# A change to a kernel

A Trainium2 kernel in raw Bass. Each change is traced through the code before it is run; then its result is given, and at the end why.

## The inputs

From the reference program:

~~~python
kernel_name = 'mk_gnn_resnorm_d1_gnn_r8_8cd8c2'
_drawn_inputs = setup_inputs
def setup_inputs(seed: int=0):
    np.random.seed(seed)
    _w = jnp.asarray
    def _rec_inputs():
        import jax
        import jax.numpy as jnp
        _gk = jax.random.key(seed)
        x = -0.000202 + 1 * jax.random.normal(jax.random.fold_in(_gk, 1), (6250, 128), jnp.float32)
        _s = jax.random.randint(jax.random.fold_in(_gk, 2), (100000,), 0, 6250, jnp.int32)
        _d = jax.random.randint(jax.random.fold_in(_gk, 3), (100000,), 0, 6250, jnp.int32)
        _loop = jnp.arange(6250, dtype=jnp.int32)
        src = jnp.concatenate([_s, _d, _loop])
        dst = jnp.concatenate([_d, _s, _loop])
        _o = jnp.argsort(dst, stable=True)
        src = src[_o]
        dst = dst[_o]
        edge_attr_128 = -6.47781e-05 + 0.999943 * jax.random.normal(jax.random.fold_in(_gk, 11), (206250, 128), jnp.float32)
        return (x, src, dst, edge_attr_128)
    x, src, dst, edge_attr_128 = _rec_inputs()
    def _L0_gnn_setup():
        import jax, jax.numpy as jnp
        import numpy as np
        N_NODES = 6250
        N_EDGES = 200000
        F = 128
        UNITS = 128
        def leaky_relu2(x):
            return jnp.where(x > 0, x, 0.2 * x)
        def glorot(key, shape):
            lim = np.sqrt(6.0 / (shape[0] + shape[1]))
            return jax.random.uniform(key, shape, jnp.float32, -lim, lim)
        key = jax.random.key(seed)
        ks = jax.random.split(key, 8)
        node = jax.random.normal(ks[0], (N_NODES, F), jnp.float32)
        edge = jax.random.normal(ks[1], (N_EDGES, F), jnp.float32)
        edge_index = jax.random.randint(ks[2], (N_EDGES, 2), 0, N_NODES, jnp.int64)
        W_lin = glorot(ks[3], (F, UNITS))
        b_lin = jnp.zeros((UNITS,), jnp.float32)
        W_att = glorot(ks[4], (2 * F, UNITS))
        b_att = jnp.zeros((UNITS,), jnp.float32)
        w_alpha = glorot(ks[5], (UNITS, 1))
        return {'node': node, 'edge': edge, 'edge_index': edge_index, 'W_lin': W_lin, 'b_lin': b_lin, 'W_att': W_att, 'b_att': b_att, 'w_alpha': w_alpha}
    _L0_gnn_all = _L0_gnn_setup()
    _L0_gnn_in = {k: v for k, v in _L0_gnn_all.items() if k in ('W_lin', 'b_lin', 'W_att', 'b_att', 'w_alpha')}
    del _L0_gnn_all
    return {'x': x, 'src': src, 'dst': dst, 'edge_attr_128': edge_attr_128, 'L0_gnn_W_lin': _L0_gnn_in['W_lin'], 'L0_gnn_b_lin': _L0_gnn_in['b_lin'], 'L0_gnn_W_att': _L0_gnn_in['W_att'], 'L0_gnn_b_att': _L0_gnn_in['b_att'], 'L0_gnn_w_alpha': _L0_gnn_in['w_alpha']}
def setup_inputs(seed=0):
    import zlib
    import numpy as np
    out = dict(_drawn_inputs(seed))
    spreads = {'L0_gnn_b_lin': (0.0, 0.1), 'L0_gnn_b_att': (0.0, 0.8)}
    factors = {}
    for name, (base, spread) in spreads.items():
        noise = np.random.default_rng([zlib.crc32(name.encode()), seed]).standard_normal(out[name].shape)
        drawn = base * np.exp(spread * noise) if base else spread * noise
        out[name] = jnp.asarray(drawn.astype(out[name].dtype))
    for name, factor in factors.items():
        out[name] = (out[name] * factor).astype(out[name].dtype)
    return out
~~~

## The kernel

This version passes the check below. Parts that the changes do not touch are left out, as marked.

~~~python
from contextlib import ExitStack
import concourse.bass as bass
from concourse import mybir
F32 = mybir.dt.float32
BF16 = mybir.dt.bfloat16
I32 = mybir.dt.int32
ALU = mybir.AluOpType
ACT = mybir.ActivationFunctionType
AX_X = mybir.AxisListType.X
P = 128
BIG = float(2.0 ** 100)
LOW = float(2.0 ** 90)
EPS = 1e-5
SLOPE = 0.2
def gnn_kernel(nc, x, src, dst, w_lin, b_lin, w_att, b_att, w_alpha, out):
    N, F = x.shape
    E = src.shape[0]
    NB = -(-N // P)
    TAIL = N - (NB - 1) * P
    C = 4
    CHUNK = C * P
    PER = 4
    UNIT = P
    U = 8
    R = 2 * F + 1
    ONES = 2 * F
    W = 512
# ... lines 28 to 34 stand in the diff
    PC = PROWS * W // P
    PAD_ROW = NB * P
    SENDER_BITS = 13
    BLOCK_BITS = SENDER_BITS + UNIT_BITS
    MARK = 1 << 30
# ... lines 40 to 46 stand in the diff
    FULL_ROWS = P - LEFT_ROWS
    FROM = [0] + [W * P + n * FULL_ROWS * W for n in range(OPEN)]
    E_L = E - FROM[OPEN]
    ROWS_L, REST_L = E_L // W, E_L % W
    LEFT_AT = [None] + [FULL_ROWS] * (OPEN - 1) + [ROWS_L + 1]
    PADS_FROM = LEFT_AT[OPEN] + LEFT_ROWS
    NL = -(-((E_L + LEFT * UNIT + PAD_PLACES) // UNIT) // PER)
    NCHS = [NO] * OPEN + [NL]
    BEGIN = [NO * s for s in range(SETS)]
# ... lines 56 to 79 stand in the diff
    ROWS_EACH = 8
    ROW_CHUNKS = -(-UNIT // ROWS_EACH)
    RING_S = 2
    COUNTS_S = 4
# ... lines 84 to 91 stand in the diff
    run_ends = [None] + [run_ends_of(s) for s in range(1, SETS)]
    SORT_FROM, SORTED_AT = [None, 1], [None]
# ... lines 94 to 112 stand in the diff
    TOTALS_AT = SORT_FROM[OPEN] + PREPARING + COUNTING + 1
    RAW_AT, LAST_AT, COUNT_AT = 12, 20, 23
    entry_at = {BEGIN[s] + 2: s for s in range(OPEN)}
# ... lines 116 to 118 left out
    GROUP = KEPT // GROUPS
# ... lines 120 to 125 left out
    come = [0] * NCH
    for k in range(NCH):
        come[k] = (come[k - U] if k >= U else 0) + 16 * len(units_by_pool[k])
# ... lines 129 to 138 stand in the diff
        if k in boundary_at:
            for kind in ("group", "lows", "old"):
                s = boundary_at[k]
# ... lines 142 to 150 stand in the diff
    sorted_dram = [nc.dram_tensor(f"windows{s}", [WINDOWS, UNIT], F32, kind="Internal").ap() for s in range(OPEN)]
    lanes_dram = [nc.dram_tensor(f"lane_list{s}", [P * W], BF16, kind="Internal").ap() for s in range(SETS)]
    with ExitStack() as ctx:
        def sb(name, shape, dt):
            return ctx.enter_context(nc.sbuf_tensor(name, shape, dt))
        def psum(name, shape, dt):
            return ctx.enter_context(nc.psum_tensor(name, shape, dt))
        def sem(name):
            return ctx.enter_context(nc.semaphore(name))
        identf = sb("identf", [P, P], F32)
        identb = sb("identb", [P, P], BF16)
# ... lines 162 to 168 stand in the diff
        bit_i = sb("bit_i", [P, 1], I32)
# ... lines 170 to 180 left out
        single_at = sb("single_at", [P, 2, UNIT], I32)
        single_rows = sb("single_rows", [P, RING_S, R], F32)
        keys_i = sb("keys", [P, 2, W], I32)
        keys = keys_i[:].bitcast(F32)
        rows_of = sb("rows_of", [P, W], F32)
# ... lines 186 to 189 left out
        senders = sb("senders", [P, 2, W], I32)
        blocks = sb("blocks", [P, KEPT], I32)
# ... lines 192 to 206 stand in the diff
        is_last = sb("is_last", [P, GROUPS], F32)
# ... lines 208 to 214 left out
        counting = sb("counting", [P, W], BF16)
# ... lines 216 to 222 stand in the diff
        block_i = sb("block_i", [P, NB + 1], I32)
        block_f = sb("block_f", [P, NB + 1], F32)
# ... lines 225 to 241 left out
        packed = sb("packed", [1, NCH], I32)
        lanes_all = sb("lanes_all", [P, LANE_RING, CHUNK], BF16)
# ... lines 244 to 250 stand in the diff
        sloped = sb("sloped", [P, 2, CHUNK], F32)
# ... lines 252 to 264 left out
        turned_ps = psum("turned_ps", [P, 4 * CHUNK], F32)
        aside = turned_ps[:, 0:CHUNK]
        weights_ps = turned_ps[:, CHUNK:2 * CHUNK]
# ... lines 268 to 273 left out
        columns_i = columns[:].bitcast(I32)
        senders_of = senders[:].rearrange("q s (c n) -> q s n c", n=P)
# ... lines 276 to 278 left out
        filled = sem("filled")
        emptied = sem("emptied")
        consts = sem("consts")
        consts_v = sem("consts_v")
# ... lines 283 to 292 left out
        counted = sem("counted")
# ... lines 294 to 299 left out
        compared = [sem(f"compared{s}") for s in range(SETS)]
        run_done = [sem(f"run_done{s}") for s in range(SETS)]
        turned = sem("turned")
        turn_out = sem("turn_out")
# ... lines 304 to 309 stand in the diff
        firsts_in = [sem(f"firsts_in{s}") for s in range(OPEN)]
        lanes_made = sem("lanes_made")
        lanes_ready = sem("lanes_ready")
        lanes_stored = [sem(f"lanes_stored{s}") for s in range(SETS)]
        lanes_in = [sem(f"lanes_in{r}") for r in range(LANE_RING)]
        unpacked = sem("unpacked")
        blocks_ready = sem("blocks_ready")
# ... lines 317 to 329 left out
        qv_stored = [sem("qv_stored0"), sem("qv_stored1")]
# ... lines 331 to 337 stand in the diff
        gathered = [sem(f"gathered{r}") for r in range(U)]
# ... lines 339 to 351 left out
        high_sums_done = sem("high_sums_done")
# ... lines 353 to 363 left out
        stored = sem("stored")
# ... lines 365 to 371 stand in the diff
        LAST_V = 4
        assert BATCHES[-1][1] * BY == NB
# ... lines 374 to 389 left out
        def place(k):
            s = min(k // NO, OPEN)
            return s, k - BEGIN[s]
        block = ctx.enter_context(nc.Block())
        @block.sync
        def _(sp):
# ... lines 396 to 474 left out
            def fetch_rows(k):
# ... lines 476 to 478 left out
                s, row = place(single_of[n])
                first = k % ROW_CHUNKS * ROWS_EACH
                if first == 0:
# ... lines 482 to 493 stand in the diff
            for k in range(NCH):
# ... lines 495 to 510 left out
        def _(pool):
            g = nc.gpsimd
            g.iota(block_i[:], pattern=[[1, NB + 1]], base=0, channel_multiplier=0).then_inc(consts, 1)
# ... lines 514 to 525 stand in the diff
            pool.wait_ge(bias_split, 1)
            for at in (low, high):
                g.tensor_tensor(bias_f[at, :], bias_f[at, :], bias_parts[at, :], ALU.subtract).then_inc(bias_split, 1)
# ... lines 529 to 541 left out
            def scatter(s):
# ... lines 543 to 545 left out
                for c in range(PER):
# ... lines 547 to 549 left out
                    ).then_inc(scattered, 16)
            scatter(0)
            pool.wait_ge(qv_stored[0], 16 * (PAIRS - PAIRS // 2))
# ... lines 553 to 566 stand in the diff
                    scatter(scatter_at[k])
                gather(k)
        @block.scalar
        def _(act):
# ... lines 571 to 602 left out
                copy_part(g, 2)
# ... lines 604 to 625 stand in the diff
                act.wait_ge(aside_ps, aside_no[name])
                a.activation(out, ps, ACT.Copy, **more).then_inc(aside_out, 1)
# ... lines 628 to 651 stand in the diff
                    act.wait_ge(leaky_ready, k - 1)
                a.activation(sloped[:, k % 2, :], hidden_ps[:, k % 2, :], ACT.Copy, scale=SLOPE).then_inc(sloped_ready, 1)
# ... lines 654 to 668 left out
            def copy_weights(k):
                act.wait_ge(weights_done, k + 1)
# ... lines 671 to 678 stand in the diff
                slope(k)
# ... lines 680 to 686 stand in the diff
                if k + 4 < NCH:
                    slope(k + 4)
                if k + 1 < NCH:
# ... lines 690 to 707 stand in the diff
                    aside_copy(("totals", OPEN), sign_sums[:], aside[:, 0:NB + 1])
                if k in absent_at:
                    aside_copy(("absent", absent_at[k]), absent[:], aside[0:NB, 0:1], scale=-1.0, bias=1.0)
# ... lines 711 to 742 left out
                                 bias=offset[:, b:b + 1]).then_inc(normed_a, 1)
# ... lines 744 to 750 stand in the diff
            pe.wait_ge(x_in, 32)
# ... lines 752 to 768 left out
            def lessen_p(g, part):
                pe.wait_ge(part_ready, 3 * g + part + 1)
                if part == 0:
                    pe.wait_ge(qv_ready, g + 1)
                for n in range(min(2, NB - 2 * g)):
                    at = (2 * g + n) * F
                    mm = t.matmul(pair_ps[g % 2][:, n, 0:F], minusb[:], p_parts[part][:, at:at + F], start=False,
# ... lines 776 to 792 stand in the diff
                        pe.wait_ge(turn_out, 2 * run + h - 1)
                    for at in range(0, PIECE, P):
                        mm = t.transpose(turned_ps[:, h * CHUNK + at:h * CHUNK + at + P],
                                         keys[:, ends_in[run], h * PIECE + at:h * PIECE + at + P], identf[:])
                    mm.then_inc(turned, 1)
                for g in TABLE_BEHIND.get(run, []):
                    table_pair(g)
            def aside_free(name):
# ... lines 801 to 816 stand in the diff
                for c in range(C):
# ... lines 818 to 824 stand in the diff
            def hidden(k, of):
# ... lines 826 to 894 left out
            def besides(k):
                if k in turn_at:
# ... lines 897 to 901 left out
                    for c in range(C):
                        mm = t.transpose(aside[:, c * P:(c + 1) * P], keys[:, ends_in[run], c * P:(c + 1) * P], identf[:])
# ... lines 904 to 915 stand in the diff
                    s = absent_at[k]
# ... lines 917 to 943 left out
        def _(dve):
            v = nc.vector
            v.memset(bias_f[:], 0.0).then_inc(filled, 1)
            v.memset(x_sb[:, NB - 1, :], 0.0).then_inc(filled, 1)
            v.memset(identf[:], 0.0).then_inc(filled, 1)
# ... lines 949 to 955 stand in the diff
            v.memset(qv_out[:, :, :, ONES:R], 1.0).then_inc(filled, 1)
            v.memset(peaks[:, 0:1], 0.5 * BIG).then_inc(filled, 1)
            dve.wait_ge(consts, 4)
            v.tensor_copy(part_f[:], part_i[:]).then_inc(consts_v, 1)
            v.tensor_copy(window_no[:], window_i[:]).then_inc(consts_v, 1)
            v.tensor_scalar(thresholds[:], block_i[:], -1.0, 0.5, ALU.mult, ALU.add).then_inc(consts_v, 1)
            v.tensor_scalar(bit_i[:], part_i[:], 1, None, ALU.bitwise_and).then_inc(consts_v, 1)
            v.tensor_copy(block_f[:], block_i[:]).then_inc(consts_v, 1)
# ... lines 964 to 970 stand in the diff
            v.tensor_scalar(pad_up[:], pad_col[:], -2.0, float(W - 1), ALU.mult, ALU.add).then_inc(pad_steps, 1)
            v.tensor_scalar(pad_turn[:], pad_row_bit[:], -1.0, 1.0, ALU.mult, ALU.add).then_inc(pad_steps, 1)
            v.tensor_scalar(pad_sign[:], pad_row_bit[:], 2.0, -1.0, ALU.mult, ALU.add).then_inc(pad_steps, 1)
# ... lines 974 to 1006 left out
            def compare_mirrored(src, dst, half):
                ins, outs = [x.rearrange("p (m t d) -> p m t d", t=2, d=half) for x in (src, dst)]
                a, b = ins[:, :, 0, :], ins[:, :, 1, ::-1]
# ... lines 1010 to 1038 stand in the diff
                if s < OPEN:
                    dve.wait_ge(kept_in[s], 16)
                    v.tensor_scalar(bits[0:NO, :], kept_i[0:NO, :], SENDER_BITS, P - 1, ALU.arith_shift_right,
                                    ALU.bitwise_and).then_inc(lanes_made, 1)
# ... lines 1043 to 1051 left out
                else:
# ... lines 1053 to 1057 left out
                    v.tensor_scalar(lane_rows[:], kept_i[:], float(PAD_ROW), float(P), ALU.is_ge, ALU.mult).then_inc(lanes_made, 1)
                    dve.wait_ge(lanes_made, s + 3)
                    v.tensor_tensor(lane_rows[:], lane_rows[:], bits[:], ALU.add).then_inc(lanes_ready, 1)
                    dve.wait_ge(*fetched_in(max(n for k, n in single_no.items() if place(k)[0] == s - 2)))
# ... lines 1062 to 1086 stand in the diff
                for n in (2, 1, 0):
# ... lines 1088 to 1132 left out
            def count_left():
                dve.wait_ge(counts_in, 16)
                v.tensor_scalar(left[:], left[:], BLOCK_BITS, 63, ALU.arith_shift_right, ALU.bitwise_and).then_inc(counted, 1)
# ... lines 1136 to 1150 stand in the diff
                    yield
            def padding():
                dve.wait_ge(aside_out, aside_no["totals", OPEN])
# ... lines 1154 to 1185 left out
            def sort_in_loop(s):
# ... lines 1187 to 1202 left out
                for n, (phase, stage) in enumerate(stages):
# ... lines 1204 to 1206 left out
                    step_of(keys[sorting, now, :], keys[sorting, 1 - now, :], 1 << stage).then_inc(compared[s], 1)
                    done, now = done + 1, 1 - now
                    if n % 2:
# ... lines 1210 to 1223 stand in the diff
                        if run == 0 and n == 0:
                            last = compare_mirrored(src, dst, PIECE)
                        elif run % 2 == 0:
                            last = compare(src, dst, W >> (n + 1))
                        elif n >= phase - LOCAL:
                            last = compare(src, dst, W >> (n - (phase - LOCAL) + 1))
                        else:
                            last = compare(src, dst, 1 << (phase - LOCAL - 1 - n))
                        now = 1 - now
                        if n < stages - 1:
                            last.then_inc(compared[s], 1)
# ... lines 1235 to 1241 stand in the diff
            pack_keys(0, slice(0, P))
            dve.wait_ge(consts_v, 6)
# ... lines 1244 to 1253 left out
            def within(now, done, mirrored=False):
# ... lines 1255 to 1259 left out
                for n in range(small + LEAD):
                    for h, stage in ((0, n), (1, n - LEAD)):
                        if 0 <= stage < small:
# ... lines 1263 to 1268 left out
                            if not end:
                                done += 1
# ... lines 1271 to 1277 stand in the diff
                if run % 2:
                    stages = phase - LOCAL
                    for h in (0, 1):
                        side = [keys[:, n, h * PIECE:(h + 1) * PIECE] for n in (now, 1 - now)]
                        dve.wait_ge(turn_out, 2 * (run - 1) + h + 1)
                        for n in range(stages):
                            if n:
                                dve.wait_ge(compared[0], done)
                            end = n == stages - 1
                            compare(side[n % 2], side[1 - n % 2], 1 << (stages - 1 - n)).then_inc(
# ... lines 1288 to 1295 stand in the diff
                                dve.wait_ge(compared[0], done)
                            end = stage == UNIT_BITS
                            compare(keys[:, now, :], keys[:, 1 - now, :], 1 << stage).then_inc(
                                run_done[0] if end else compared[0], 1)
                            now, done = 1 - now, done if end else done + 1
# ... lines 1301 to 1309 stand in the diff
            dve.wait_ge(blk_packed, 4)
# ... lines 1311 to 1369 left out
            def besides(k):
                nonlocal sorting_now, steps
                for s in range(1, SETS):
                    if k == SORT_FROM[s]:
                        sorting_now, steps = sort_in_loop(s), 0
                    if SORT_FROM[s] <= k <= SORTED_AT[s]:
                        next(sorting_now)
                        steps += 1
# ... lines 1378 to 1384 stand in the diff
                    find_senders(senders_at[k])
# ... lines 1386 to 1475 left out
~~~

## The check

Each version is built for the chip and then run in the instruction-level simulator with its race detector on. The run must end, and the outputs must be finite and agree with the reference within bounds. A version can fail by a data race, a semaphore race, a deadlock, NaN or inf, wrong values, a read of memory that it has not written, or a refusal by the build. The simulator fills memory that was never written with NaN and refuses most reads of bytes that still belong to an earlier tile.

## Change 1, to the kernel above

~~~diff
--- before.py
+++ after.py
@@ -28,7 +28,6 @@
     PIECE = W // 2
     LOCAL = W.bit_length() - 1
     PHASES = LOCAL + P.bit_length() - 1
-    RUNS = 2 * (PHASES - LOCAL)
     UNIT_BITS = UNIT.bit_length() - 1
     PAD_PLACES = NB * (UNIT - 1)
     PROWS = -(-PAD_PLACES // W)
@@ -40,7 +39,8 @@
     OPEN = 3
     SETS = OPEN + 1
     WINDOWS = W * P // UNIT
-    LEFT = NB - 1
+    HALVES = 2
+    LEFT = HALVES * (NB - 1)
     KEPT = WINDOWS - LEFT
     NO = KEPT // PER
     LEFT_ROWS = LEFT * UNIT // W
@@ -56,24 +56,29 @@
     NCH = sum(NCHS)
     EACH_LEFT = LEFT * UNIT // P
     assert F == P and KEPT == NO * PER and LEFT * UNIT == LEFT_ROWS * W and NO <= P and NB <= 50
-    assert 0 < REST_L and PADS_FROM % 2 == 1 and PADS_FROM < 64 < PADS_FROM + PROWS <= P
+    assert 0 < REST_L and PADS_FROM % 2 == 1 and 64 < PADS_FROM < 96 and PADS_FROM + PROWS <= P
     assert PAD_ROW % P == 0 and PAD_ROW + P <= 1 << SENDER_BITS and W == CHUNK
+    def phases_of(s):
+        return PHASES if s == OPEN else PHASES - HALVES.bit_length() + 1
+    def runs_of(s):
+        return 2 * (phases_of(s) - LOCAL)
     def phase_of(run):
         return LOCAL + (run + 1) // 2
-    def stages_of(run):
+    def stages_of(s, run):
         stages = LOCAL if run % 2 == 0 else (run + 1) // 2
-        if run == RUNS - 1:
+        if run == runs_of(s) - 1:
             stages += LOCAL - UNIT_BITS
         return stages
     starts_in, ends_in, now = [], [], 0
-    for run in range(RUNS):
+    for run in range(runs_of(OPEN)):
         starts_in.append(now)
-        now = (now + (LOCAL * (LOCAL + 1) // 2 if run == 0 else stages_of(run))) % 2
+        now = (now + (LOCAL * (LOCAL + 1) // 2 if run == 0 else stages_of(OPEN, run))) % 2
         ends_in.append(now)
         now = 1 - now
-    PAD_AT, SORTED = ends_in[0], ends_in[-1]
+    PAD_AT = ends_in[0]
+    SORTED = [(starts_in[runs_of(s) - 1] + stages_of(s, runs_of(s) - 1)) % 2 for s in range(SETS)]
     PREPARING = 3
-    COUNTING = 6
+    COUNTING = 11
     PADDING = 10
     GAP = 1
     LANE_RING = 4
@@ -84,8 +89,8 @@
     def run_ends_of(s):
         step = PREPARING + LOCAL * (LOCAL - 1) // 4 + (COUNTING + PADDING if s == OPEN else 0)
         ends = []
-        for run in range(RUNS):
-            step += -(-stages_of(run) // 2)
+        for run in range(runs_of(s)):
+            step += -(-stages_of(s, run) // 2)
             ends.append(step - 1)
             step += GAP
         return ends
@@ -94,19 +99,19 @@
     for s in range(1, SETS):
         SORTED_AT.append(SORT_FROM[s] + run_ends[s][-1])
         SORT_FROM.append(SORTED_AT[s] + 14)
-    turn_at = {SORT_FROM[s] + run_ends[s][run] + 1: (s, run) for s in range(1, SETS) for run in range(RUNS - 1)}
+    turn_at = {SORT_FROM[s] + run_ends[s][run] + 1: (s, run) for s in range(1, SETS) for run in range(runs_of(s) - 1)}
     rows_at = {SORTED_AT[s] + 1: s for s in range(1, SETS)}
     windows_at = {SORTED_AT[s] + 2: s for s in range(1, OPEN)}
-    before_at = {SORTED_AT[s] + 3: s for s in range(1, OPEN)}
-    places_at = {SORTED_AT[s] + 4: s for s in range(1, OPEN)}
+    order_at = {SORTED_AT[s] + 3: s for s in range(1, OPEN)}
+    places_at = {SORTED_AT[s] + 4 + n: (s, n) for s in range(1, OPEN) for n in (0, 1)}
     edges_at = {SORTED_AT[s] + 12: s + 1 for s in range(1, OPEN)}
-    scatter_at = {SORTED_AT[s] + 13: s for s in range(1, OPEN)}
-    read_at = {SORTED_AT[s] + 17: s for s in range(1, OPEN)}
+    scatter_at = {SORTED_AT[s] + 14: s for s in range(1, OPEN)}
+    read_at = {SORTED_AT[s] + 18: s for s in range(1, OPEN)}
     left_at = {SORT_FROM[s] + 6: s for s in range(1, SETS)}
-    cols_at = {SORTED_AT[s] + 13: s for s in range(1, OPEN)}
-    lanes_at = {SORTED_AT[s] + (12 if s < OPEN else 3): s for s in range(1, SETS)}
-    store_at = {SORTED_AT[s] + (20 if s < OPEN else 11): s for s in range(1, SETS)}
-    senders_at = {SORTED_AT[s] + (15 if s < OPEN else 4): s for s in range(1, SETS)}
+    cols_at = {SORTED_AT[s] + 14: s for s in range(1, OPEN)}
+    lanes_at = {SORTED_AT[s] + (13 if s < OPEN else 3): s for s in range(1, SETS)}
+    store_at = {SORTED_AT[s] + (21 if s < OPEN else 11): s for s in range(1, SETS)}
+    senders_at = {SORTED_AT[s] + (16 if s < OPEN else 4): s for s in range(1, SETS)}
     blocks_at = {at + 1: s for at, s in senders_at.items()}
     EMPTY_AT = SORTED_AT[OPEN - 1] + 3
     PADS_AT = SORT_FROM[OPEN] + PREPARING + COUNTING + LOCAL * (LOCAL - 1) // 4 + PADDING - 1
@@ -129,10 +134,10 @@
     assert all(at + U + 2 < BEGIN[s] for at, s in senders_at.items())
     assert all(at < BEGIN[s + 1] - 4 for at, s in group_at.items() for s in [s[0]])
     aside_no = {}
-    for name in (("rows", 0), ("before", 0), ("cols", 0)):
+    for name in (("rows", 0), ("order", 0), ("cols", 0)):
         aside_no[name] = len(aside_no) + 1
     for k in range(NCH):
-        for kind, at in (("turn", turn_at), ("rows", rows_at), ("before", before_at), ("cols", cols_at),
+        for kind, at in (("turn", turn_at), ("rows", rows_at), ("order", order_at), ("cols", cols_at),
                          ("totals", {TOTALS_AT: OPEN}), ("absent", absent_at), ("group", group_at)):
             if k in at:
                 aside_no[(kind, at[k])] = len(aside_no) + 1
@@ -142,9 +147,9 @@
                 aside_no[(kind, (s, GROUPS - 1) if kind == "group" else s)] = len(aside_no) + 1
     QUADS = -(-NB // 4)
     PAIRS = -(-NB // 2)
-    TABLE_BEFORE = [0, 1, 2, 3, 4, 5, 6, 7]
-    TABLE_BEHIND = {1: [8, 9], 3: [10, 11], 5: [12, 13], 6: [14], 7: [15, 16], 8: [17], 9: [18, 19], 10: [20], 11: [21, 22], 12: [23]}
-    TABLE_LAST = [24]
+    TABLE_BEFORE = [0, 1, 2, 3, 4, 5, 6]
+    TABLE_BEHIND = {1: [7, 8], 3: [9, 10], 5: [11, 12], 6: [13], 7: [14, 15], 8: [16], 9: [17, 18], 10: [19, 20]}
+    TABLE_LAST = [21, 22, 23, 24]
     table = nc.dram_tensor("qv_table", [(NB + 1) * P, R], F32, kind="Internal").ap()
     flat_table = table.rearrange("n r -> (n r)")
     pads_dram = nc.dram_tensor("pads", [P, PC], F32, kind="Internal").ap()
@@ -162,7 +167,6 @@
         minusb = sb("minusb", [P, P], BF16)
         onesb = sb("onesb", [P, P], BF16)
         other = sb("other", [P, P], BF16)
-        earlier = sb("earlier", [P, P], F32)
         part_f = sb("part_f", [P, 1], F32)
         onesf = sb("onesf", [P, P], F32)
         part_i = sb("part_i", [P, 1], I32)
@@ -192,15 +196,14 @@
         limits = sb("limits", [P, 2, PER], F32)
         limit_blocks = sb("limit_blocks", [P, 2, PER], I32)
         mixed_up = sb("mixed_up", [P, PER], F32)
-        mixed_sum = sb("mixed_sum", [P, PER], F32)
-        mixed_before = sb("mixed_before", [P, PER], F32)
-        mixed_place = sb("mixed_place", [P, PER], F32)
-        before = sb("before", [P, 1], F32)
-        unmoved = sb("unmoved", [P, PER], F32)
+        rank_block = sb("rank_block", [P, PER], F32)
+        rank = sb("rank", [P, PER], F32)
+        ranks = sb("ranks", [P, PER * P], F32)
+        lower = sb("lower", [P, 2, PER * P], BF16)
+        place_f = sb("place_f", [P, PER], F32)
         place_i = sb("place_i", [P, PER], I32)
         window_i = sb("window_i", [P, PER], I32)
         window_no = sb("window_no", [P, PER], F32)
-        window_up = sb("window_up", [P, PER], F32)
         firsts = sb("firsts", [P, 2, GROUPS], I32)
         first_blocks = sb("first_blocks", [P, 2, GROUPS], I32)
         first_f = sb("first_f", [P, GROUPS], F32)
@@ -216,7 +219,7 @@
         signs = sb("signs", [P, NB + 1], F32)
         left = sb("left", [P, EACH_LEFT], I32)
         left_f = sb("left_f", [P, EACH_LEFT], F32)
-        reached = sb("reached", [P, 10, EACH_LEFT], F32)
+        reached = sb("reached", [P, 5, EACH_LEFT], F32)
         left_counts = sb("left_counts", [P, 50], F32)
         all_signs = sb("all_signs", [P, NB + 1], F32)
         thresholds = sb("thresholds", [P, NB + 1], F32)
@@ -244,7 +247,6 @@
         fresh = sb("fresh", [P, NCH * 2 * PER], BF16)
         peaks = sb("peaks", [P, 2 + 2 * KEPT], F32)
         lows = sb("lows", [P, 2 * KEPT], F32)
-        index = sb("index", [P, U, C], I32)
         rows = sb("rows", [P, U, C, R], F32)
         onehotT = sb("onehotT", [P, 4, CHUNK], BF16)
         leaky = sb("leaky", [P, 2, CHUNK], F32)
@@ -304,6 +306,7 @@
         aside_ps = sem("aside_ps")
         aside_out = sem("aside_out")
         windowed = sem("windowed")
+        ranked = sem("ranked")
         placed = sem("placed")
         scattered = sem("scattered")
         kept_in = [sem(f"kept_in{s}") for s in range(OPEN)]
@@ -331,7 +334,6 @@
         pad_rows_ready = sem("pad_rows_ready")
         pad_rows_stored = sem("pad_rows_stored")
         w_cols_ready = sem("w_cols_ready")
-        indexed = sem("indexed")
         single_found = sem("single_found")
         single_ready = sem("single_ready")
         fetched = [sem(f"fetched{n}") for n in range(COUNTS_S)]
@@ -365,7 +367,7 @@
         SLICES = 7
         BY = NB // SLICES
         LEAD = 2
-        FILLS = 12
+        FILLS = 11
         X_STEP = 4
         assert SLICES * BY == NB
         BATCHES = [(0, 3), (3, 5), (5, 6), (6, 7)]
@@ -482,12 +484,12 @@
                     sp.wait_ge(single_ready, s + 1)
                     if n >= RING_S:
                         sp.wait_ge(high_sums_done, single_of[n - RING_S] + 1)
-                for r in range(first, min(first + ROWS_EACH, UNIT), 4):
+                for r in range(first, min(first + ROWS_EACH, UNIT), 8):
                     starts = nc.values_load_multi_w_load_instructions(
-                        single_at[row:row + 1, s % 2, r:r + 4], engines=(mybir.EngineType.SP,), min_val=0,
+                        single_at[row:row + 1, s % 2, r:r + 8], engines=(mybir.EngineType.SP,), min_val=0,
                         max_val=(PAD_ROW + P - 1) * R,
                         skip_runtime_bounds_check_because="they are rows of the table, times the length of a row")[1]
-                    for i in range(4):
+                    for i in range(8):
                         sp.dma_start(single_rows[r + i:r + i + 1, n % RING_S, :],
                                      flat_table[bass.ds(starts[i], R)].rearrange("(a r) -> a r", a=1)
                                      ).then_inc(fetched_in(n)[0], 16)
@@ -514,12 +516,10 @@
             g.iota(part_i[:], pattern=[[0, 1]], base=0, channel_multiplier=1).then_inc(consts, 1)
             g.iota(pad_i[:], pattern=[[1, PC]], base=0, channel_multiplier=PC).then_inc(consts, 1)
             g.iota(window_i[:], pattern=[[1, PER]], base=0, channel_multiplier=PER).then_inc(consts, 1)
-            pool.wait_ge(filled, 7)
+            pool.wait_ge(filled, 6)
             for t, one in ((identf, 1.0), (identb, 1.0), (minusb, -1.0), (other, 0.0)):
                 g.affine_select(out=t[:], in_=t[:], compare_op=ALU.not_equal, fill=one, base=0,
                                 pattern=[[-1, P]], channel_multiplier=1).then_inc(consts, 1)
-            g.affine_select(out=earlier[:], in_=earlier[:], compare_op=ALU.is_gt, fill=0.0, base=0,
-                            pattern=[[1, P]], channel_multiplier=-1).then_inc(consts, 1)
             pool.wait_ge(weights_in, 11 * 16)
             low, high = slice(32, 64), slice(64, 96)
             g.tensor_copy(bias_parts[:], bias_f[:]).then_inc(bias_split, 1)
@@ -553,14 +553,16 @@
             pool.wait_ge(qv_stored[1], 16 * (PAIRS // 2))
             pool.wait_ge(pad_rows_stored, 16)
             def gather(k):
-                pool.wait_ge(indexed, k + 1)
+                s, n = place(k)
+                if n == 0:
+                    pool.wait_ge(unpacked, s + 1)
                 if k >= U:
                     pool.wait_ge(high_sums_done, k - U + 1)
                 pool.nop(nofuse=True)
                 for c in units_by_pool[k]:
                     g.indirect_dma_start(
                         out=rows[:, k % U, c, :], out_offset=None, in_=table,
-                        in_offset=bass.IndirectOffsetOnAxis(ap=index[:, k % U, c:c + 1], axis=0),
+                        in_offset=bass.IndirectOffsetOnAxis(ap=senders[:, s % 2, c * P + n:c * P + n + 1], axis=0),
                     ).then_inc(gathered[k % U], 16)
             for k in range(NCH):
                 if k in scatter_at:
@@ -604,22 +606,22 @@
             copy_xT(0)
             for g in TABLE_BEFORE:
                 table_pair(g)
-            def piece_out(run, from_ps, to_keys):
+            def piece_out(s, run, from_ps, to_keys):
                 phase = phase_of(run)
                 if run % 2:
                     return a.activation(to_keys, from_ps, ACT.Identity)
-                last = phase + 1 == PHASES
+                last = phase + 1 == phases_of(s)
                 turn = dict(t=2 if last else 4, q=1 << (phase - LOCAL))
                 ins = from_ps.rearrange("p (g t q) -> p g t q", **turn)
                 outs = to_keys.rearrange("p (g t q) -> p g t q", **turn)
                 same, other_way = (slice(0, 1), slice(1, 2)) if last else (slice(0, 4, 3), slice(1, 3))
                 a.activation(outs[:, :, same, :], ins[:, :, same, :], ACT.Identity)
                 return a.activation(outs[:, :, other_way, :], ins[:, :, other_way, :], ACT.Identity, scale=-1.0)
-            for run in range(RUNS - 1):
+            for run in range(runs_of(0) - 1):
                 for h in (0, 1):
                     act.wait_ge(turned, 2 * run + h + 1)
                     at = slice(h * PIECE, (h + 1) * PIECE)
-                    piece_out(run, turned_ps[:, h * CHUNK:h * CHUNK + PIECE], keys[:, 1 - ends_in[run], at]).then_inc(turn_out, 1)
+                    piece_out(0, run, turned_ps[:, h * CHUNK:h * CHUNK + PIECE], keys[:, 1 - ends_in[run], at]).then_inc(turn_out, 1)
                 for g in TABLE_BEHIND.get(run, []):
                     table_pair(g)
             def aside_copy(name, out, ps, **more):
@@ -628,24 +630,16 @@
             def rows_out(s):
                 if s:
                     act.wait_ge(scattered, 64 * min(s, OPEN))
-                aside_copy(("rows", s), rows_of[:], aside)
-            def before_out(s):
-                aside_copy(("before", s), before[:], aside[:, 0:1])
+                    aside_copy(("rows", s), rows_of[:], aside)
+                else:
+                    act.wait_ge(turned, 2 * (runs_of(0) - 1) + 1)
+                    a.activation(rows_of[:], weights_ps, ACT.Copy).then_inc(aside_out, 1)
             def columns_out(s):
                 aside_copy(("cols", s), columns[:].rearrange("p (c n) -> p c n", n=P)[:, :, 0:NO],
                            aside.rearrange("p (c n) -> p c n", n=P)[:, :, 0:NO])
             rows_out(0)
-            before_out(0)
             for g in TABLE_LAST:
                 table_pair(g)
-            columns_out(0)
-            def stage_index(k):
-                s, n = place(k)
-                if k >= U:
-                    act.wait_ge(gathered[k % U], come[k - U])
-                if n == 0:
-                    act.wait_ge(unpacked, s + 1)
-                a.activation(index[:, k % U, :], senders_of[:, s % 2, n, :], ACT.Copy).then_inc(indexed, 1)
             def slope(k):
                 act.wait_ge(hidden_done, k + 1)
                 if k >= 2:
@@ -671,8 +665,6 @@
                 if k >= 2:
                     act.wait_ge(high_sums_done, k - 1)
                 a.activation(weights[:, k % 2, :], weights_ps, ACT.Copy).then_inc(weights_ready, 1)
-            for k in range(U):
-                stage_index(k)
             for k in range(4):
                 if k >= 2:
                     weigh(k - 2)
@@ -680,7 +672,6 @@
                 if k >= 2:
                     lessen(k - 2)
             copy_weights(0)
-            stage_index(U)
             def step(k):
                 if k + 2 < NCH:
                     weigh(k + 2)
@@ -690,18 +681,14 @@
                     copy_weights(k + 1)
                 if k + 2 < NCH:
                     lessen(k + 2)
-                if k + U + 1 < NCH:
-                    stage_index(k + U + 1)
                 besides(k)
             def besides(k):
                 if k in turn_at:
                     s, run = turn_at[k]
                     act.wait_ge(aside_ps, aside_no["turn", (s, run)])
-                    piece_out(run, aside, keys[:, 1 - ends_in[run], :]).then_inc(aside_out, 1)
+                    piece_out(s, run, aside, keys[:, 1 - ends_in[run], :]).then_inc(aside_out, 1)
                 if k in rows_at:
                     rows_out(rows_at[k])
-                if k in before_at:
-                    before_out(before_at[k])
                 if k in cols_at:
                     columns_out(cols_at[k])
                 if k == TOTALS_AT:
@@ -744,7 +731,7 @@
         @block.tensor
         def _(pe):
             t = nc.tensor
-            pe.wait_ge(consts, 9)
+            pe.wait_ge(consts, 8)
             pe.wait_ge(filled, FILLS)
             pe.wait_ge(weights_in, 11 * 16)
             pe.wait_ge(bias_split, 7)
@@ -776,17 +763,17 @@
                                   stop=(part == 1), skip_group_check=True)
                 mm.then_inc(p_less, 1)
             def table_pair(g):
+                lessen_p(g, 0)
                 if g % 2 == 0 and g // 2 + 1 < QUADS:
                     turn_x(g // 2 + 1)
                 if g + 1 < PAIRS:
                     project(g + 1)
-                lessen_p(g, 0)
                 lessen_p(g, 1)
             turn_x(0)
             project(0)
             for g in TABLE_BEFORE:
                 table_pair(g)
-            for run in range(RUNS - 1):
+            for run in range(runs_of(0) - 1):
                 for h in (0, 1):
                     pe.wait_ge(run_done[0], 2 * run + h + 1)
                     if run:
@@ -801,16 +788,20 @@
                 pe.wait_ge(aside_out, aside_no[name] - 1)
             def turn_rows(s):
                 if s == 0:
-                    pe.wait_ge(turn_out, 2 * (RUNS - 1))
-                pe.wait_ge(run_done[s], 2 * RUNS + 1 if s == 0 else RUNS)
+                    pe.wait_ge(turn_out, 2 * (runs_of(s) - 1))
+                pe.wait_ge(run_done[s], 2 * runs_of(s) + 1 if s == 0 else runs_of(s))
                 aside_free(("rows", s))
                 for c in range(C):
-                    mm = t.transpose(aside[:, c * P:(c + 1) * P], keys[:, SORTED, c * P:(c + 1) * P], identf[:])
+                    mm = t.transpose(aside[:, c * P:(c + 1) * P], keys[:, SORTED[s], c * P:(c + 1) * P], identf[:])
                 mm.then_inc(aside_ps, 1)
-            def count_before(s):
-                pe.wait_ge(windowed, 8 * s + 5)
-                aside_free(("before", s))
-                t.matmul(aside[:, 0:1], earlier[:], mixed_sum[:, PER - 1:PER], start=True, stop=True).then_inc(aside_ps, 1)
+                if s == 0:
+                    for c in range(C):
+                        mm = t.transpose(weights_ps[:, c * P:(c + 1) * P], keys[:, SORTED[s], c * P:(c + 1) * P], identf[:])
+                    mm.then_inc(turned, 1)
+            def spread_ranks(s):
+                pe.wait_ge(windowed, 7 * s + 7)
+                aside_free(("order", s))
+                t.matmul(aside, onesf[:], ranks[:], start=True, stop=True).then_inc(aside_ps, 1)
             def turn_kept(s):
                 pe.wait_ge(kept_in[s], 16)
                 aside_free(("cols", s))
@@ -818,7 +809,7 @@
                     mm = t.transpose(aside[:, c * P:c * P + NO], kept[0:NO, c * P:(c + 1) * P], identf[0:NO, 0:NO])
                 mm.then_inc(aside_ps, 1)
             turn_rows(0)
-            count_before(0)
+            spread_ranks(0)
             for g in TABLE_LAST:
                 table_pair(g)
             turn_kept(0)
@@ -904,12 +895,12 @@
                     mm.then_inc(aside_ps, 1)
                 if k in rows_at:
                     turn_rows(rows_at[k])
-                if k in before_at:
-                    count_before(before_at[k])
+                if k in order_at:
+                    spread_ranks(order_at[k])
                 if k in cols_at:
                     turn_kept(cols_at[k])
                 if k == TOTALS_AT:
-                    pe.wait_ge(counted, 2 + 2 * 5 + 1)
+                    pe.wait_ge(counted, 2 + 2 * 10 + 1)
                     aside_free(("totals", OPEN))
                     t.matmul(aside[:, 0:NB + 1], onesf[:], all_signs[:], start=True, stop=True).then_inc(aside_ps, 1)
                 if k in absent_at:
@@ -949,7 +940,6 @@
             v.memset(identb[:], 0.0).then_inc(filled, 1)
             v.memset(minusb[:], 0.0).then_inc(filled, 1)
             v.memset(other[:], -BIG).then_inc(filled, 1)
-            v.memset(earlier[:], 1.0).then_inc(filled, 1)
             v.memset(onesf[:], 1.0).then_inc(filled, 1)
             v.memset(onesb[:], 1.0).then_inc(filled, 1)
             v.memset(pad_rows[:], 0.0).then_inc(filled, 1)
@@ -964,7 +954,6 @@
             v.memset(signs[:, 0:1], float(W)).then_inc(signed, 1)
             dve.wait_ge(consts_v, 4)
             v.tensor_scalar(row_sign[:], bit_i[:], -2.0, 1.0, ALU.mult, ALU.add).then_inc(consts_v, 1)
-            v.tensor_scalar(window_up[:], window_no[:], -1.0, float(WINDOWS - 1), ALU.mult, ALU.add).then_inc(consts_v, 1)
             v.tensor_scalar(pad_row_bit[:], pad_i[:], LOCAL, 1, ALU.arith_shift_right, ALU.bitwise_and).then_inc(pad_steps, 1)
             v.tensor_scalar(pad_col[:], pad_i[:], W - 1, None, ALU.bitwise_and).then_inc(pad_steps, 1)
             dve.wait_ge(pad_steps, 2)
@@ -1010,29 +999,39 @@
                 v.tensor_tensor(outs[:, :, 0, :], a, b, ALU.min)
                 return v.tensor_tensor(outs[:, :, 1, :], a, b, ALU.max)
             def find_windows(s):
-                n = 8 * s
-                dve.wait_ge(aside_out, aside_no["rows", s])
-                windows = rows_of[:].rearrange("p (c e) -> p c e", c=PER)
+                n = 7 * s
+                dve.wait_ge(aside_ps if s == 0 else aside_out, aside_no["rows", s])
+                windows = (aside if s == 0 else rows_of[:]).rearrange("p (c e) -> p c e", c=PER)
                 v.tensor_reduce(limits[:, 0, :], windows, AX_X, ALU.max).then_inc(windowed, 1)
                 v.tensor_reduce(limits[:, 1, :], windows, AX_X, ALU.min).then_inc(windowed, 1)
                 dve.wait_ge(windowed, n + 2)
-                v.tensor_scalar(limit_blocks[:], limits[:].bitcast(I32), BLOCK_BITS, None, ALU.arith_shift_right).then_inc(windowed, 1)
+                v.tensor_scalar(limit_blocks[:], limits[:].bitcast(I32), BLOCK_BITS, 63, ALU.arith_shift_right,
+                                ALU.bitwise_and).then_inc(windowed, 1)
                 dve.wait_ge(windowed, n + 3)
                 v.tensor_tensor(mixed_up[:], limit_blocks[:, 0, :], limit_blocks[:, 1, :], ALU.not_equal).then_inc(windowed, 1)
                 dve.wait_ge(windowed, n + 4)
-                v.tensor_tensor_scan(mixed_sum[:], mixed_up[:], mixed_up[:], 0.0, ALU.add, ALU.max).then_inc(windowed, 1)
+                v.scalar_tensor_tensor(out=rank_block[:], in0=mixed_up[:], scalar=64.0, in1=limit_blocks[:, 0, :],
+                                       op0=ALU.mult, op1=ALU.max).then_inc(windowed, 1)
                 dve.wait_ge(windowed, n + 5)
-                v.tensor_tensor(mixed_before[:], mixed_sum[:], mixed_up[:], ALU.subtract).then_inc(windowed, 1)
-                v.tensor_tensor(unmoved[:], mixed_up[:], window_up[:], ALU.mult).then_inc(windowed, 1)
-            def find_places(s):
-                dve.wait_ge(aside_out, aside_no["before", s])
-                dve.wait_ge(windowed, 8 * s + 7)
-                v.scalar_tensor_tensor(out=mixed_place[:], in0=mixed_before[:], scalar=before[:], in1=window_no[:],
-                                       op0=ALU.add, op1=ALU.subtract).then_inc(windowed, 1)
-                dve.wait_ge(windowed, 8 * s + 8)
-                if s:
-                    dve.wait_ge(scattered, 64 * s)
-                v.tensor_tensor(place_i[:], unmoved[:], mixed_place[:], ALU.subtract).then_inc(placed, 1)
+                v.scalar_tensor_tensor(out=rank[:], in0=rank_block[:], scalar=float(WINDOWS), in1=window_no[:],
+                                       op0=ALU.mult, op1=ALU.add).then_inc(windowed, 1)
+                dve.wait_ge(windowed, n + 6)
+                v.tensor_tensor(ranks[:].rearrange("p (c n) -> p c n", c=PER), identf[:].unsqueeze(1).to_broadcast([P, PER, P]),
+                                rank[:].unsqueeze(2).to_broadcast([P, PER, P]), ALU.mult).then_inc(windowed, 1)
+            def find_places(s, half):
+                dve.wait_ge(aside_ps, aside_no["order", s])
+                if half:
+                    dve.wait_ge(ranked, 3 * s + 2)
+                for c in (0, 1) if half == 0 else (2, 3):
+                    last = v.tensor_scalar(lower[:, c % 2, :], aside, rank[:, c:c + 1], None, ALU.is_lt, ALU.add,
+                                           accum_out=place_f[:, c:c + 1])
+                    last.then_inc(aside_out if c == PER - 1 else ranked, 1)
+                if half:
+                    dve.wait_ge(ranked, 3 * (s + 1))
+                    dve.wait_ge(aside_out, aside_no["order", s])
+                    if s:
+                        dve.wait_ge(scattered, 64 * s)
+                    v.tensor_copy(place_i[:], place_f[:]).then_inc(placed, 1)
             def find_lanes(s):
                 if s:
                     dve.wait_ge(lanes_stored[s - 1], 16)
@@ -1062,25 +1061,27 @@
                     v.tensor_scalar(single_at[:, s % 2, :], kept_i[:, (PER - 1) * UNIT:PER * UNIT], float(R), None,
                                     ALU.mult).then_inc(single_ready, 1)
             def columns_of(s):
-                whole = columns_i if s < OPEN else keys_i[:, SORTED, :]
+                whole = aside.bitcast(I32) if s == 0 else columns_i if s < OPEN else keys_i[:, SORTED[s], :]
                 return whole.rearrange("p (c n) -> p n c", n=P)[:, 0:NCHS[s], :]
             def find_senders(s):
-                if s < OPEN:
+                if s == 0:
+                    dve.wait_ge(aside_ps, aside_no["cols", s])
+                elif s < OPEN:
                     dve.wait_ge(aside_out, aside_no["cols", s])
                 else:
-                    dve.wait_ge(run_done[s], RUNS)
+                    dve.wait_ge(run_done[s], runs_of(s))
                 if s >= 2:
-                    dve.wait_ge(indexed, BEGIN[s - 1])
+                    dve.wait_ge(high_sums_done, BEGIN[s - 1])
                 v.tensor_scalar(senders_of[:, s % 2, 0:NCHS[s], :], columns_of(s), (1 << SENDER_BITS) - 1, None,
                                 ALU.bitwise_and).then_inc(unpacked, 1)
             def find_blocks(s):
                 units = NCHS[s] * PER
                 v.tensor_scalar(blocks[:, 0:units].rearrange("p (n c) -> p n c", c=PER), columns_of(s), BLOCK_BITS, 63,
-                                ALU.arith_shift_right, ALU.bitwise_and).then_inc(blocks_ready, 1)
-                dve.wait_ge(blocks_ready, s + 1)
+                                ALU.arith_shift_right, ALU.bitwise_and).then_inc(blocks_ready if s else aside_out, 1)
+                dve.wait_ge(*((blocks_ready, s) if s else (aside_out, aside_no["cols", 0])))
                 if s == OPEN:
                     v.tensor_scalar(blocks[:, 0:units], blocks[:, 0:units], float(NB - 1), None, ALU.min).then_inc(blocks_ready, 1)
-                    dve.wait_ge(blocks_ready, s + 2)
+                    dve.wait_ge(blocks_ready, s + 1)
                 four = blocks[0:1, 0:units].rearrange("a (w n) -> a n w", n=4)
                 words = packed[:, BEGIN[s]:BEGIN[s] + NCHS[s]]
                 v.tensor_copy(words, four[:, 3, :]).then_inc(blk_packed, 1)
@@ -1136,15 +1137,15 @@
                 dve.wait_ge(counted, 1)
                 v.tensor_copy(left_f[:], left[:]).then_inc(counted, 1)
                 yield
-                for q in range(5):
+                for q in range(10):
                     dve.wait_ge(counted, 2 + 2 * q)
-                    v.tensor_tensor(reached[:], left_f[:].unsqueeze(1).to_broadcast([P, 10, EACH_LEFT]),
-                                    block_f[:, 10 * q:10 * q + 10].unsqueeze(2).to_broadcast([P, 10, EACH_LEFT]),
+                    v.tensor_tensor(reached[:], left_f[:].unsqueeze(1).to_broadcast([P, 5, EACH_LEFT]),
+                                    block_f[:, 5 * q:5 * q + 5].unsqueeze(2).to_broadcast([P, 5, EACH_LEFT]),
                                     ALU.is_ge).then_inc(counted, 1)
                     dve.wait_ge(counted, 3 + 2 * q)
-                    v.tensor_reduce(left_counts[:, 10 * q:10 * q + 10], reached[:], AX_X, ALU.add).then_inc(counted, 1)
-                    if q == 4:
-                        dve.wait_ge(counted, 12)
+                    v.tensor_reduce(left_counts[:, 5 * q:5 * q + 5], reached[:], AX_X, ALU.add).then_inc(counted, 1)
+                    if q == 9:
+                        dve.wait_ge(counted, 22)
                         dve.wait_ge(signed, NB + 1)
                         v.scalar_tensor_tensor(out=all_signs[:], in0=left_counts[:], scalar=2.0, in1=signs[:],
                                                op0=ALU.mult, op1=ALU.add).then_inc(counted, 1)
@@ -1210,14 +1211,14 @@
                         yield
                 if s == OPEN:
                     yield from padding()
-                for run in range(RUNS):
+                for run in range(runs_of(s)):
                     if run:
                         for gap in range(GAP):
                             yield
                         now = starts_in[run]
                         dve.wait_ge(aside_out, aside_no["turn", (s, run - 1)])
                         sorting = slice(0, P)
-                    stages, phase = stages_of(run), phase_of(run)
+                    stages, phase = stages_of(s, run), phase_of(run)
                     for n in range(stages):
                         dve.wait_ge(compared[s], done)
                         src, dst = keys[sorting, now, :], keys[sorting, 1 - now, :]
@@ -1235,7 +1236,7 @@
                             done += 1
                         else:
                             last.then_inc(run_done[s], 1)
-                            assert steps == run_ends[s][run] and now == ends_in[run]
+                            assert steps == run_ends[s][run] and now == (SORTED[s] if run == runs_of(s) - 1 else ends_in[run])
                         if n % 2 or n == stages - 1:
                             yield
             dve.wait_ge(edges_in[0], 32)
@@ -1271,7 +1272,7 @@
                                 left_to[h] = done
                 return done
             done = within(now, done, mirrored=True)
-            for run in range(1, RUNS):
+            for run in range(1, runs_of(0)):
                 phase, now = phase_of(run), starts_in[run]
                 if run == 3:
                     make_pad_rows()
@@ -1288,8 +1289,8 @@
                                 run_done[0] if end else compared[0], 1)
                             if not end:
                                 done += 1
-                    if run == RUNS - 1:
-                        dve.wait_ge(run_done[0], 2 * RUNS)
+                    if run == runs_of(0) - 1:
+                        dve.wait_ge(run_done[0], 2 * runs_of(0))
                         now = (now + stages) % 2
                         for stage in range(LOCAL - 1, UNIT_BITS - 1, -1):
                             if stage < LOCAL - 1:
@@ -1301,9 +1302,10 @@
                 else:
                     dve.wait_ge(turn_out, 2 * run)
                     done = within(now, done)
-            assert now == SORTED
+            assert now == SORTED[0]
             find_windows(0)
-            find_places(0)
+            find_places(0, 0)
+            find_places(0, 1)
             find_lanes(0)
             find_senders(0)
             find_blocks(0)
@@ -1378,7 +1380,7 @@
                 if k in windows_at:
                     find_windows(windows_at[k])
                 if k in places_at:
-                    find_places(places_at[k])
+                    find_places(*places_at[k])
                 if k in lanes_at:
                     find_lanes(lanes_at[k])
                 if k in senders_at:
~~~

### Trace

1. The hunks in order:
- Constants: `HALVES = 2`, `LEFT`, `phases_of`, `runs_of`, `stages_of(s, run)`, per-set `SORTED`, `COUNTING = 11`.
- Schedule tables: "before" becomes "order", `places_at` has two halves, and several tables move by one.
- `TABLE_*` lists are redistributed.
- Buffers: `earlier`, `index`, `unmoved`, `window_up`, `mixed_*` go. `rank`, `ranks`, `lower`, `place_f` come. `reached` is reshaped.
- Semaphores: `ranked` in, `indexed` out, `FILLS = 11`.
- SP loads 8 offsets at a time. Pool fills less and gathers straight from `senders`.
- ACT: `piece_out(s, ...)`, and `rows_out(0)` reads `weights_ps`.
- PE: waits on consts 8, `lessen_p(g, 0)` moved up, second transposes for set 0, `spread_ranks`.
- DVE: `find_windows`, `find_places`, set 0 read from `aside`, counting in fives, loops to `runs_of`.

2. Shapes. NB = 49, so LEFT = 96, KEPT = 416, NO = 104, LEFT_ROWS = 24, FULL_ROWS = 104, EACH_LEFT = 96. FROM = 0, 65536, 118784, 172032. E_L = 34218, ROWS_L = 66, REST_L = 426. PADS_FROM = 67 + 24 = 91, odd and between 64 and 96. PROWS = 13 and 91 + 13 = 104 <= 128. NL = 103. The printed assertions hold.

3. Does the shortened sort leave ordered halves? LOCAL = 9 and PHASES = 16. Sets 0..2 have 15 phases and 12 runs, set 3 has 14 runs. After run 10, phase is 14, so `last` holds with q = 32. Rows with bit 5 set are negated, which removes the sign, so the last phase sorts both 64-row halves upward. Each half holds at most 48 mixed windows, together 96 = LEFT. The loss of a phase is covered.

4. Buffer parity. ends_in is 1,1,1,0,0,0,0,1,1,1,1,0,0,0. Run 11 starts in 0 and takes 6 + 2 stages, so SORTED[0..2] = 0. Run 13 starts in 1 and takes 9, so SORTED[3] = 0. On set 0, `now` is 0 after six stages and 0 after two more, so the assertion closes. `run_done[0]` reaches 24 + 1, as `turn_rows` waits.

5. Schedule. Set 1: 21 + 43 + 11 - 1 = 74, so SORTED_AT = 75. SORT_FROM[2] = 89, SORTED_AT[2] = 163, SORT_FROM[3] = 177. Set 3: 42 + 52 + 13 - 1 = 106, so 283. senders_at is 91, 179, 287; plus 10 gives 101 < 104, 189 < 208, 297 < 312. Scatter, read, lanes, cols and senders all move by one, so their distances stay. Places finish at +5 and the scatter is at +14.

6. Ranks. The mask 63 after a shift by 20 removes MARK. The rank is at most 64·512 + 511 = 33279, exact in fp32. `ranks[q, c*128+n] = ident[q, n]*rank[q, c]`, so the ones matmul puts rank[n, c] in every partition of one full bank (512 fp32). The count under `is_lt` is a permutation: unmixed windows by block, mixed last. This still leaves kept windows ordered by block, with both halves merged.

7. `windowed` counts two reductions and five steps, 7 per set, matching `7 * s + 7`. Who orders DVE's read of `identf` after Pool's `affine_select`? DVE waits only on consts 4, but `aside_ps` comes from PE, which waited on consts 8. Ordered.

8. Fill counts. Pool's targets are within the first six memsets. The eleven are bias_f, x_sb, identf, identb, minusb, other, onesf, onesb, pad_rows, qv_out, peaks. Consts: four iotas and four selects, 8. `consts_v` still has row_sign sixth. The counts agree.

9. `find_places`. c = 0 and 1 raise `ranked` to 3s + 2. Half 1 waits for it before reusing `lower` slots. c = 2 raises it to 3s + 3, c = 3 raises `aside_out`, and both are waited on before `place_f` is copied. Can PE overwrite `aside` before c = 2 has read it? c = 3 is behind c = 2 on DVE, whose queue is strict FIFO. The Trainium skill says the next Vector op starts only when the pipe is empty unless it is not held. The printed compare pair likewise signals only from its second instruction. The accumulated output is F32 and only the scratch is BF16; DVE may read PSUM and has one tensor input from it.

10. Set 0 handover. PE writes `aside` (aside_ps 1), then `weights_ps` (turned 22 + 1 = 23, the value ACT waits for). These are different banks, so DVE and ACT do not collide. ACT raises `aside_out` to 1. `spread_ranks(0)` waits on windowed 7 and aside_out 1, so both readers are done. DVE raises 2 at c = 3. `turn_kept(0)` waits for 2, `find_senders(0)` and `find_blocks(0)` read the bank, and the latter raises 3. Each waiter has one possible contributor per value. Does the scatter see `rows_of`? `placed` follows aside_ps 2, which follows ACT's copy. Yes.

11. `blocks_ready` is now 1, 2, 3 and 4 for sets 1..3, matching the waits `s` and `s + 1`. A wait on it elsewhere would be in lines left out.

12. Gather without `index`. The column `c*P+n` is the element `senders_of[:, s, n, c]` copied before. `unpacked >= s + 1` covers the write. Reuse: `find_senders(2)` waits for high_sums_done 104, so all gathers of set 0 have landed and been consumed; set 3 waits for 208. The slot is free. DVE at 179 and 287 is far beyond those values, so there is no cycle.

13. Table. 7 + 14 + 4 = 25 pairs, each once, the BEHIND keys within runs 0..10. PE now waits for `part_ready` 3g + 1 before `turn_x` and `project(g + 1)`. Would ACT need either before part 0 of g? The body of ACT's `table_pair` is left out, so this stays open; part 0 itself depends on pair g's own projection.

14. Counting. Ten trips of five blocks: 2 + 20 = 22, then 23, which PE waits for. One yield plus ten gives COUNTING = 11. The largest slice of `block_f` ends at 50 = NB + 1.

15. The pad rows now start at 91 instead of 55. The body of `padding()` and the start of `sort_in_loop` are left out. Data is in buffer 0 after 36 stages and PAD_AT is 1, so a fill of the other buffer would be overwritten by the remaining nine stages in the sorted rows. The printed lines show no fault.

16. SP loads 8 offsets per step; 128 and ROWS_EACH divide evenly. SBUF grows by about 4 KiB for `ranks` and `lower`, partly offset by `earlier`, `index`, `peaks` and `lows`; the total cannot be formed.

17. Weighing: no printed line yields a fault. The riskiest new access is DVE reading set 0 straight from `aside`, closed by windowed 7 and by `aside_out` raised from `find_blocks(0)`. The remaining doubts are the reordered PE wait in `table_pair`, a possible deadlock, and the pad rows past 64. The forecast is a pass.

Verdict before the run: it passes the check (chance of passing: 80 in 100).

### Result

The version passed the check.

## Why change 1 passed

A near version failed with a data race:

~~~text
RaceCondition: Single-core race (core 0)
WRITE(lower) without proper synchronization with prior op WRITE(lower) which is DVE instruction #407, but this WRITE is only synchronized with DVE instructions through #406.
Prior Instruction I-68175 : DVE TensorScalarPtr wait:S[aside_ps]>=2 out=[dt.bfloat16@lower_set:[[512, 128], [1, 512]], dt.float32@place_f_set:[[4, 128], [1, 1]]] in=[dt.float32@turned_ps_set:[[2048, 128], [1, 512]], dt.float32@rank_set:[[4, 128], [1, 1]]] op0=AluOpType.is_lt reverse0=False op1=AluOpType.add reverse1=False apply_transpose=False is_tensor_scalar_addr=False is_scalar_tensor_tensor=False is_tensor_tensor_scan=False negate_second_output=False  update:S[ranked]++1
[cut]
~~~

From that version to this one:

~~~diff
--- before.py
+++ after.py
@@ -200,5 +200,5 @@
         rank = sb("rank", [P, PER], F32)
         ranks = sb("ranks", [P, PER * P], F32)
-        lower = sb("lower", [P, PER * P], BF16)
+        lower = sb("lower", [P, 2, PER * P], BF16)
         place_f = sb("place_f", [P, PER], F32)
         place_i = sb("place_i", [P, PER], I32)
@@ -1021,6 +1021,8 @@
             def find_places(s, half):
                 dve.wait_ge(aside_ps, aside_no["order", s])
+                if half:
+                    dve.wait_ge(ranked, 3 * s + 2)
                 for c in (0, 1) if half == 0 else (2, 3):
-                    last = v.tensor_scalar(lower[:], aside, rank[:, c:c + 1], None, ALU.is_lt, ALU.add,
+                    last = v.tensor_scalar(lower[:, c % 2, :], aside, rank[:, c:c + 1], None, ALU.is_lt, ALU.add,
                                            accum_out=place_f[:, c:c + 1])
                     last.then_inc(aside_out if c == PER - 1 else ranked, 1)
~~~

The easiest place to break is `find_places`. Its four comparisons all write the scratch tile `lower`, which no printed line reads; only the sums in `place_f` are used. In this version c = 0 and c = 1 write different slots through `lower[:, c % 2, :]` and raise `ranked` to 3s + 2. The second half then waits with `dve.wait_ge(ranked, 3 * s + 2)` before c = 2 and c = 3 reuse those slots.

The near version had one slot, `lower[:]`, and no such wait. Its message names two writes of `lower`: the prior one is DVE #407, and the later one is synchronized only through #406. The prior write carries `wait:S[aside_ps]>=2` and raises `ranked`. With s = 0 that fits the first comparison of a half, so the pair is likely c = 0 and c = 1.

The deciding rule is the one behind the message: two writes of the same bytes on DVE need a wait or an explicit drain between them, and queue order is not counted. Separate slots remove the conflict inside a half, and the wait removes it between the halves. The last copy is covered by `dve.wait_ge(ranked, 3 * (s + 1))` together with the wait on `aside_out`.

The trace in hindsight. The forecast was right. Step 9 decided it: it counted `ranked` to 3s + 2 after c = 0 and 1, and tied that value to the reuse of the `lower` slots. It did not ask about c = 0 against c = 1 by name, which the two slots settle. The closing step ranked the direct read of `aside` as riskiest, while the near run shows the scratch tile was the tighter spot.

One detail of step 1 is false: it lists `mixed_*` among the buffers that go, but `mixed_up` stays and `find_windows` still writes and reads it. Nothing later in the trace rests on that. Steps 13 and 15 rested on left-out bodies, and step 16 left the space total open. The pass settles all three for the build and the simulator: no deadlock, right values and enough space. It does not settle step 9's reliance on DVE order between c = 2 and c = 3 on a chip, which was not run.

To carry over. When a change adds several DVE instructions that dump unused results into one scratch tile, check every pair of writes to that tile for its own slot, or for a wait that covers the earlier write or an explicit drain between them, even though nothing reads the tile.
